# A change to a kernel

A Trainium2 kernel in raw Bass for eight cores. Each change is traced through the code before it is run; then its result is given, and at the end why.

## The inputs

The reference program's inputs, by name, type and shape, before any split over the cores:

~~~text
x: float32 [8, 128, 256]
ctx_2048: float32 [8, 128, 256]
mask_1xSxS2_ff0: float32 [1, 128, 128]
L0_xattn_Wq: float32 [256, 2048]
L0_xattn_bq: float32 [2048]
L0_xattn_Wk: float32 [256, 512]
L0_xattn_bk: float32 [512]
L0_xattn_Wv: float32 [256, 512]
L0_xattn_bv: float32 [512]
L0_xattn_Wo: float32 [2048, 256]
L0_xattn_qn_w: float32 [128]
L0_xattn_kn_w: float32 [128]
L0_ffn_gate_weight: float32 [32, 256]
L0_ffn_gate_up_proj: float32 [32, 192, 256]
L0_ffn_down_proj: float32 [32, 256, 96]
L1_xattn_wq: float32 [256, 256]
L1_xattn_bq: float32 [256]
L1_xattn_wkv: float32 [512, 256]
L1_xattn_bkv: float32 [512]
L1_xattn_wp: float32 [256, 256]
L1_xattn_bp: float32 [256]
L1_ffn_gate_w: float32 [1024, 256]
L1_ffn_gate_b: float32 [1024]
L1_ffn_val_w: float32 [1024, 256]
L1_ffn_val_b: float32 [1024]
L1_ffn_out_w: float32 [256, 1024]
L1_ffn_out_b: float32 [256]
~~~

## The kernel

This version passes the check below. Parts that the changes do not touch are left out, as marked.

~~~python
from contextlib import ExitStack
import concourse.bass as bass
from concourse import mybir
P = 128
BANK = 512
F32 = mybir.dt.float32
F32R = mybir.dt.float32r
BF16 = mybir.dt.bfloat16
ALU = mybir.AluOpType
ACT = mybir.ActivationFunctionType
AX_X = mybir.AxisListType.X
CORES = 8
B, S, D = 8, 128, 256
KC = D // P
NH0, NKV0, HD0 = 16, 4, 128
GH = NH0 // NKV0
NE, TOPK, INTER = 32, 8, 96
THRESHOLD = 0.8
EG = 4
NG = NE // EG
GW = EG * INTER
GT = GW // P
NH1 = 16
HD1 = D // NH1
HC = P // HD1
HB = 4
VW = HD1 + 1
LAST1 = D - HB * HD1
HIDDEN = 4 * D
HALF = HIDDEN // 2
QUARTER = HIDDEN // 4
POOLS = 208
QUADRANT = 32
HP = QUADRANT // HD1
HT = HIDDEN // P
RND = 12582912.0
LN_EPS, RMS_EPS = 1e-5, 1e-6
WGU = 2 * KC * GW
WDN = GT * D
WM = WGU + WDN
LEAD = 4
AHEAD = 3
SPLIT_DOWN = (1, 3, 4, 5, 6)
WHOLE_DOWN = tuple(g for g in range(NG) if g not in SPLIT_DOWN)
WARM_START, WARM_KEYS, WARM_QUERY, WARM_MAXIMA, WARM_NORM, WARM_PROBS, WARM_OUT, WARM_HIDDEN = 11, 1, 8, 1, 15, 2, 6, 15
BQ0, BV0, QN, KN, BQ1, BK1 = (slice(a, a + n) for a, n in ((0, NH0), (16, NKV0), (20, 1), (21, 1), (22, KC), (24, KC)))
COLS = 26
BV1, BP, BG, BVAL, BO = (slice(a, a + n) for a, n in (
    (0, D), (D, D), (2 * D, HIDDEN), (2 * D + HIDDEN, HIDDEN), (2 * D + 2 * HIDDEN, D)))
ROWS = 3 * D + 2 * HIDDEN
K_MADE, K_SQ, K_SUMS, K_NORM, K_SCALED, K_TURNED, K_KEPT = range(1, 8)
SIGNALS = """
x_in ctx_in cols_in mask_in bk_in wk_in wv_in gate_in wkv1_in wqp_in bias1_in wf_in0 wf_in1 wf_in2 out_stored
ident ones bk_zeroed head_mask powers key_scale
vpe1 rstd1 xn1 x1_turned x1_kept vpe2 rstd2 xn2 x2_turned x2_kept vpe3 rstd3 vpe4 rstd4
keys0 v_made v_kept
q_made q_kept q_sq ssq q_eps q_norm scores scores_read maxima exps sums_inverted probs p_turned p_kept pv o_kept y0 x1_added
logits r_max ex x_hi x_lo wgu_hi wgu_lo wdn_hi wdn_lo
# ... lines 59 to 61 left out
wsum gamma_made gamma_ready wf_raw wf_clipped wf_ready
x3_scale x3_ready x3_turned x3_kept q1_made q1_kept0 q1_kept1 s1 s1_max s1_exp p1_turned p1_kept0 p1_kept1
pv1 o1_made o1_by_127 o_ready o_turned o1_kept out1 x2_biased x3_added
x4_ready x4_turned x4_kept mm_gate mm_val gate_b_split val_biased gate_silu
h_inv h_ready0 h_ready1 hid_pool hid_dve hid_by_127 hid_turned hid_kept0 hid_kept1 ffn_out x3_biased done
chain
""".split()
def build(nc, io, out):
    with ExitStack() as ctx:
        room = ctx
        def sb(name, shape, dt=F32):
            return room.enter_context(nc.sbuf_tensor(name, shape, dt))
        psum = ctx.enter_context(nc.psum_tensor("psum", [P, 8 * BANK], F32))
        bank = [psum[:, i * BANK:(i + 1) * BANK] for i in range(8)]
        s = {n: ctx.enter_context(nc.semaphore(n)) for n in SIGNALS}
        wq_in = [ctx.enter_context(nc.semaphore(f"wq_in{g}")) for g in range(NKV0)]
        wo_in = [ctx.enter_context(nc.semaphore(f"wo_in{g}")) for g in range(NKV0)]
        wm_in = [ctx.enter_context(nc.semaphore(f"wm_in{g}")) for g in range(NG)]
# ... lines 80 to 86 left out
        wm = sb("wm", [P, NG, WM])
        wf = sb("wf", [P, 3, KC * HIDDEN])
        bias1 = sb("bias1", [P, ROWS])
        ident = sb("ident", [P, P])
        ones = sb("ones", [P, P])
        pos_half = sb("pos_half", [P, 1])
# ... lines 93 to 96 left out
        seen = sb("seen", [P, 2])
# ... lines 98 to 102 left out
        mv = sb("mv", [P, 4, 2])
        vpe = sb("vpe", [P, 4])
        rstd = sb("rstd", [P, 4])
# ... lines 106 to 151 left out
        wp_t = sb("wp_t", [P, KC, D])
        q1_bias = sb("q1_bias", [P, KC, S])
        gamma = sb("gamma", [P, 3])
        ginv = sb("ginv", [P, 3])
        w_ffn = sb("w_ffn", [P, 3, KC * HIDDEN], BF16)
        amax = sb("amax", [P, 4])
        scale = sb("scale", [P, 4])
        inv = sb("inv", [P, 4])
        low = sb("low", [P, 4])
        whole = sb("whole", [P, D])
        centred = sb("centred", [P, D])
        nmax1 = sb("nmax1", [P, NH1])
        rinv1 = sb("rinv1", [P, NH1])
        x2b = sb("x2b", [P, D])
        x3 = sb("x3", [P, D])
        x3b = sb("x3b", [P, D])
        x4_t = sb("x4_t", [P, KC, S], BF16)
        unit = sb("unit", [P, 3])
        inv_unit = sb("inv_unit", [P, 1])
        unit_hi = sb("unit_hi", [P, 1], F32R)
        v1b = sb("v1b", [P, NH1, VW])
        attention1 = ctx.enter_context(ExitStack())
        room = attention1
# ... lines 175 to 200 left out
        wp_hi = sb("wp_hi", [P, KC, D], F32R)
        wp_lo = sb("wp_lo", [P, KC, D], F32R)
        o1_127 = sb("o1_127", [P, D])
        attention1.close()
        room = ctx
        units = sb("units", [P, 3 * QUADRANT])
        units_t = sb("units_t", [3 * QUADRANT, P], F32R)
        gate_b = sb("gate_b", [3 * QUADRANT, HIDDEN], F32R)
        gate_s = sb("gate_s", [P, HIDDEN])
        val = sb("val", [P, HIDDEN])
        hid = sb("hid", [P, HIDDEN + 2])
        hid_127 = sb("hid_127", [P, HIDDEN])
        hid_rnd = sb("hid_rnd", [P, HIDDEN])
        hid_t = sb("hid_t", [P, HT, S], BF16)
        y = sb("y", [P, D])
        SA, SB, TURN, QA, QB, PT, OT, ACC = 0, 7, 2, 4, 5, 6, 3, 1
# ... lines 217 to 222 left out
        s1_bank = (bank[4], bank[5], bank[6], bank[7])
        H_BANK = (0, 4, 5, 3)
        turned_quarter = lambda i: by_head(bank[H_BANK[i]][:, 0:QUARTER], QUARTER // P)
        turned_place = lambda i: hid_t[:, i * HT // 4:(i + 1) * HT // 4, :]
        EARLY, LATE = 4, 5
        block = ctx.enter_context(nc.Block())
        def wait_kept(engine, g):
            if g in SPLIT_DOWN:
                engine.wait_ge(s["h_split"], SPLIT_DOWN.index(g) + 1)
            else:
                engine.wait_ge(s["h_kept"], WHOLE_DOWN.index(g) + 1)
        def turned_bank(g):
            return bank[0] if g >= LEAD and g % 2 == 0 else bank[TURN]
# ... lines 236 to 270 left out
        def _(pe):
            def turn(to, src, n, signal):
                for c in range(n):
                    last = nc.tensor.transpose(to[:, c * P:(c + 1) * P], src[:, c * P:(c + 1) * P], ident[:, :])
                last.then_inc(s[signal], 1)
            def keep_clock(n, to):
                for _ in range(n):
                    nc.tensor.matmul(to[:, 0:P], ones[:, :], ones[:, :], start=True, stop=True)
# ... lines 279 to 307 left out
            def turn_keys():
                pe.wait_ge(s["keys0"], K_SCALED)
                turn(bank[PT], k_scaled, NKV0, "keys0")
# ... lines 311 to 391 left out
            def weight_sizes(first, end):
                pe.wait_ge(s["wsum"], end)
                nc.tensor.matmul(bank[SB][:, first:end], ones[:, :], wsum[:, first:end], start=True, stop=True).then_inc(s["gamma_made"], 1)
# ... lines 395 to 491 left out
            def biased_scores1(c):
                for j in range(4):
                    nc.tensor.matmul(place(j, c), q1_bias[quadrant(j), c, :], kd[quadrant(j), c, :, :], start=True, stop=False)
# ... lines 495 to 547 left out
            pe.wait_ge(s["o1_kept"], 1)
            pe.wait_ge(s["wp_split"], 2)
            for part in (wp_hi, wp_lo):
                for c in range(KC):
# ... lines 552 to 554 left out
            keep_clock(WARM_NORM, bank[5])
            pe.wait_ge(s["x4_ready"], 1)
            turn(bank[TURN], whole, KC, "x4_turned")
            pe.wait_ge(s["x4_kept"], 1)
            pe.wait_ge(s["wf_ready"], 2)
            for half in range(2):
                at = slice(half * HALF, (half + 1) * HALF)
                for c in range(KC):
                    last = nc.tensor.matmul(s1_bank[2 + half], x4_t[:, c, :], w_ffn[:, 1, c * HIDDEN:][:, at],
                                            start=c == 0, stop=c == KC - 1)
                    if half == 0 and c == 0:
                        pe.wait_ge(s["x4_ready"], 2)
                        nc.tensor.transpose(bank[TURN][0:3 * QUADRANT, 0:P], units[:, :], ident[:, :]).then_inc(s["x4_turned"], 1)
                last.then_inc(s["mm_val"], 1)
                for c in range(KC):
                    nc.tensor.matmul(s1_bank[half], x4_t[:, c, :], w_ffn[:, 0, c * HIDDEN:][:, at], start=c == 0, stop=False)
                if half == 0:
                    pe.wait_ge(s["x4_kept"], 2)
                    pe.wait_ge(s["gate_b_split"], 2)
                nc.tensor.matmul(s1_bank[half], units_t[:, :], gate_b[:, at], start=False, stop=True).then_inc(s["mm_gate"], 1)
            keep_clock(WARM_HIDDEN, bank[TURN])
            for quarter, signal, n in ((0, "h_ready0", 1), (3, "h_ready1", 1), (1, "h_ready0", 2), (2, "h_ready0", 2)):
                pe.wait_ge(s[signal], n)
                turn(bank[H_BANK[quarter]], hid_rnd[:, quarter * QUARTER:(quarter + 1) * QUARTER], QUARTER // P, "hid_turned")
            pe.wait_ge(s["wf_ready"], 3)
            for i, (quarter, signal, n) in enumerate(((0, "hid_kept1", 1), (3, "hid_kept0", 1), (1, "hid_kept1", 2), (2, "hid_kept0", 2))):
                pe.wait_ge(s[signal], n)
                for r in range(HT // 4):
                    c = quarter * HT // 4 + r
                    last = nc.tensor.matmul(bank[ACC][:, 0:D], hid_t[:, c, :], w_ffn[:, 2, c * D:(c + 1) * D],
                                            start=i == 0 and r == 0, stop=i == 3 and r == HT // 4 - 1)
            last.then_inc(s["ffn_out"], 1)
        @block.vector
        def _(dve):
            steps = [0]
            def chained(ins):
                steps[0] += 1
                ins.then_inc(s["chain"], 1)
                dve.wait_ge(s["chain"], steps[0])
            def moments(n, src):
                i = n - 1
                chained(nc.vector.bn_stats(stats[:, i, :], src))
                chained(nc.vector.bn_aggr(mv[:, i, :], stats[:, i, :]))
            def variance(n):
                i = n - 1
                nc.vector.tensor_scalar(vpe[:, i:i + 1], mv[:, i, 1:2], LN_EPS, None, ALU.add).then_inc(s[f"vpe{n}"], 1)
            def normed(n, src):
                i = n - 1
                dve.wait_ge(s[f"rstd{n}"], 1)
                return nc.vector.tensor_scalar(xn[:, :], src[:, :], mv[:, i, 0:1], rstd[:, i:i + 1], ALU.subtract, ALU.mult)
            def normed_and_quantised(n, src, i, floor):
                a = amax[:, i:i + 1]
                moments(n, src)
                nc.vector.tensor_scalar(low[:, i:i + 1], mv[:, n - 1, 1:2], LN_EPS, floor ** 2, ALU.add, ALU.mult).then_inc(s[f"vpe{n}"], 1)
                ins = nc.vector.tensor_scalar(centred[:, :], src, mv[:, n - 1, 0:1], None, ALU.subtract)
                variance(n)
                chained(ins)
                chained(nc.vector.tensor_reduce(a, centred[:, :], AX_X, ALU.max, apply_absolute_value=True))
                dve.wait_ge(s[f"rstd{n}"], 1)
                chained(nc.vector.tensor_scalar(a, a, 1.0 / 127.0, low[:, i:i + 1], ALU.mult, ALU.max))
                inverse = nc.vector.reciprocal(inv[:, i:i + 1], a)
                if n == 3:
                    dve.wait_ge(s["rstd3"], 2)
                    nc.vector.tensor_scalar(scale[:, i:i + 1], a, rstd[:, n - 1:n], None, ALU.mult).then_inc(s["x3_scale"], 1)
                chained(inverse)
                return nc.vector.tensor_scalar(whole[:, :], centred[:, :], inv[:, i:i + 1], RND, ALU.mult, ALU.add)
            nc.vector.memset(ones[:, :], 1.0).then_inc(s["ones"], 1)
            nc.vector.memset(bk_row[:, :], 0.0).then_inc(s["bk_zeroed"], 1)
            dve.wait_ge(s["x_in"], 16)
            moments(1, x[:, :])
            variance(1)
            normed(1, x).then_inc(s["xn1"], 1)
            dve.wait_ge(s["cols_in"], 16)
            nc.vector.scalar_tensor_tensor(key_scale[:, :], cols[:, QN], float(HD0) ** 0.5, cols[:, KN], ALU.mult, ALU.mult
# ... lines 629 to 664 left out
            def invert_sums(g):
                dve.wait_ge(s["exps"], g + 1)
                nc.vector.reciprocal(rinv[:, heads(g)], rsum[:, heads(g)]).then_inc(s["sums_inverted"], 1)
# ... lines 668 to 721 left out
            chained(nc.vector.bn_aggr(mv[:, 1, :], stats[:, 1, :]))
            nc.vector.tensor_scalar(xn[:, :], x1[:, :], mv[:, 1, 0:1], None, ALU.subtract).then_inc(s["xn2"], 1)
            nc.vector.tensor_scalar(vpe[:, 1:2], mv[:, 1, 1:2], LN_EPS, None, ALU.add).then_inc(s["vpe2"], 1)
            def gammas(n, at):
                dve.wait_ge(s["gamma_made"], n)
                chained(nc.vector.tensor_scalar(gamma[:, at], bank[SB][:, at], 1.0 / (D * HIDDEN), 1e-5, ALU.mult, ALU.max))
                nc.vector.reciprocal(ginv[:, at], gamma[:, at]).then_inc(s["gamma_ready"], 1)
            def low_x():
                dve.wait_ge(s["x_hi"], 1)
                nc.vector.tensor_tensor(xl[:, :, :], xn_t[:, 1], xh[:, :, :].bitcast(F32), ALU.subtract).then_inc(s["x_lo"], 1)
            gammas(1, slice(0, 2))
            nc.vector.memset(r_prob[:, NE:], -1.0)
            dve.wait_ge(s["logits"], 1)
            dve.wait_ge(s["rstd2"], 1)
            chained(nc.vector.tensor_reduce(r_max[:, :], bank[TURN][:, D:D + NE], AX_X, ALU.max, negate=True))
            nc.vector.tensor_tensor(r_max[:, :], r_max[:, :], rstd[:, 1:2], ALU.mult).then_inc(s["r_max"], 1)
            dve.wait_ge(s["ex"], 1)
            chained(nc.vector.reciprocal(r_inv[:, :], r_sum[:, :]))
# ... lines 740 to 767 left out
            def clipped_wf(j):
                dve.wait_ge(s["wf_raw"], j + 1)
                nc.vector.tensor_scalar(wf[:, j, :], wf[:, j, :], RND + 1.0, RND - 1.0, ALU.min, ALU.max).then_inc(s["wf_clipped"], 1)
            def ternary_wf(j):
                dve.wait_ge(s["wf_clipped"], j + 1)
                nc.vector.tensor_scalar(w_ffn[:, j, :], wf[:, j, :], RND, None, ALU.subtract).then_inc(s["wf_ready"], 1)
# ... lines 774 to 816 left out
            gammas(2, slice(2, 3))
            dve.wait_ge(s["down"], NG)
            x2 = bank[ACC][:, 0:D]
            normed_and_quantised(3, x2, 0, 1e-8).then_inc(s["x3_ready"], 1)
            nc.vector.tensor_tensor(x2b[:, :], x2, bias1[:, BP], ALU.add).then_inc(s["x2_biased"], 1)
            dve.wait_ge(s["x3_turned"], 2)
            chained(nc.vector.tensor_copy(token_scale[:, :], bank[ACC][:, 0:S]))
# ... lines 824 to 827 left out
            def largest1(n):
                c, pair = divmod(n, 2)
                dve.wait_ge(s["s1"], c + 1)
                first = (0 if c else 4) + 2 * pair
                four = psum[:, first * BANK:(first + 2) * BANK].rearrange("p (j u k) -> p j u k", j=2, u=4)[:, :, 0:HP]
                nc.vector.tensor_reduce(nmax1[:, n * HB:(n + 1) * HB].rearrange("p (j i) -> p j i", j=2), four, AX_X, ALU.max,
                                        negate=True).then_inc(s["s1_max"], 1)
            def keep_probs1(j):
                dve.wait_ge(s["p1_turned"], j + 1)
                nc.vector.tensor_copy(p1_t[:, j, :], p1_bank[j]).then_inc(s[f"p1_kept{j % 2}"], 1)
# ... lines 838 to 845 left out
            keep_probs1(0)
            largest1(3)
            keep_probs1(1)
            ternary_wf(1)
            chained(nc.vector.memset(o1[:, D + 1:], 127.0 * 1e-8))
            keep_probs1(3)
            dve.wait_ge(s["pv1"], 3)
# ... lines 853 to 860 left out
            dve.wait_ge(s["o1_by_127"], 2)
            nc.vector.tensor_scalar(whole[:, :], o1_127[:, :], inv[:, 1:2], RND, ALU.mult, ALU.add).then_inc(s["o_ready"], 1)
            scaled = nc.vector.tensor_scalar(scale[:, 1:2], amax[:, 1:2], 1.0 / 127.0, None, ALU.mult)
            clipped_wf(2)
            chained(scaled)
            dve.wait_ge(s["out1"], 1)
            nc.vector.scalar_tensor_tensor(x3[:, :], bank[0][:, 0:D], scale[:, 1:2], x2b[:, :], ALU.mult, ALU.add
                                           ).then_inc(s["x3_added"], 1)
            dve.wait_ge(s["x3_added"], 1)
            normed_and_quantised(4, x3[:, :], 2, 1e-5 / 127.0).then_inc(s["x4_ready"], 1)
            dve.wait_ge(s["rstd4"], 2)
            for j in range(2):
                last = nc.vector.scalar_tensor_tensor(unit[:, j:j + 1], amax[:, 2:3], rstd[:, 3:4], gamma[:, j:j + 1], ALU.mult, ALU.mult)
            chained(last)
            chained(nc.vector.reciprocal(inv_unit[:, :], unit[:, 0:1]))
            dve.wait_ge(s["units_zeroed"], 1)
            chained(nc.vector.tensor_copy(unit_hi[:, :], inv_unit[:, :]))
            for row in range(2):
                nc.vector.tensor_copy(units[:, row * QUADRANT:row * QUADRANT + 1], unit_hi[:, :].bitcast(F32))
            nc.vector.tensor_tensor(units[:, 2 * QUADRANT:2 * QUADRANT + 1], inv_unit[:, :], unit_hi[:, :].bitcast(F32), ALU.subtract
                                    ).then_inc(s["x4_ready"], 1)
            chained(nc.vector.memset(hid[:, HIDDEN + 1:], 1e-5))
            halves = [slice(half * HALF, (half + 1) * HALF) for half in range(2)]
            for half in range(2):
                dve.wait_ge(s["mm_val"], half + 1)
                nc.vector.scalar_tensor_tensor(val[:, halves[half]], bank[6 + half], unit[:, 1:2], bias1[:, BVAL][:, halves[half]],
                                               ALU.mult, ALU.add).then_inc(s["val_biased"], 1)
            def hidden(half):
                dve.wait_ge(s["gate_silu"], half + 1)
                dve.wait_ge(s["val_biased"], half + 1)
                at = slice(half * HALF + POOLS, (half + 1) * HALF)
                nc.vector.tensor_tensor(hid[:, at], gate_s[:, at], val[:, at], ALU.mult).then_inc(s["hid_dve"], 1)
            largest = lambda to, src: nc.vector.tensor_reduce(to, src, AX_X, ALU.max, apply_absolute_value=True)
            hidden(0)
            dve.wait_ge(s["hid_dve"], 1)
            dve.wait_ge(s["hid_pool"], 1)
            first = largest(hid[:, HIDDEN:HIDDEN + 1], hid[:, 0:HALF])
            hidden(1)
            chained(first)
            dve.wait_ge(s["hid_dve"], 2)
            dve.wait_ge(s["hid_pool"], 2)
            chained(largest(amax[:, 3:4], hid[:, HALF:]))
            nc.vector.reciprocal(inv[:, 3:4], amax[:, 3:4]).then_inc(s["h_inv"], 1)
            dve.wait_ge(s["h_inv"], 1)
            dve.wait_ge(s["hid_by_127"], 2)
            for at in (slice(0, QUARTER), slice(QUARTER, 3 * QUARTER)):
                nc.vector.tensor_scalar(hid_rnd[:, at], hid_127[:, at], inv[:, 3:4], RND, ALU.mult, ALU.add).then_inc(s["h_ready0"], 1)
            nc.vector.tensor_scalar(unit[:, 2:3], amax[:, 3:4], gamma[:, 2:3], 1.0 / 127.0, ALU.mult, ALU.mult)
            for i, quarter in ((1, 3), (3, 2)):
                dve.wait_ge(s["hid_turned"], i + 1)
                nc.vector.tensor_scalar(turned_place(quarter), turned_quarter(quarter), RND, None, ALU.subtract).then_inc(s["hid_kept0"], 1)
            dve.wait_ge(s["ffn_out"], 1)
            dve.wait_ge(s["x3_biased"], 1)
            nc.vector.scalar_tensor_tensor(y[:, :], bank[ACC][:, 0:D], unit[:, 2:3], x3b[:, :], ALU.mult, ALU.add).then_inc(s["done"], 1)
        @block.scalar
        def _(act):
# ... lines 917 to 972 left out
            def sizes(j):
                act.wait_ge(s[f"wf_in{j}"], 16)
                act.wait_ge(s["q_made"], NKV0)
                if j == 2:
                    act.wait_ge(s["down"], 1)
                    own, src = wm[:, 0, 0:KC * HIDDEN], wf[:, j, :]
                else:
                    own, src = wq[:, j * KC:(j + 1) * KC], wf[:, j, :].rearrange("p (g c n) -> p g c n", g=KC, c=KC)
                nc.scalar.activation(own, src, ACT.Abs, accum_out=wsum[:, j:j + 1]).then_inc(s["wsum"], 1)
# ... lines 982 to 1003 left out
            def keep_hidden(g):
                act.wait_ge(s["h_turned"], g + 1)
                if g >= 2:
                    act.wait_ge(s["down"], g - 1)
                if g not in SPLIT_DOWN:
                    nc.scalar.activation(h0_t[:, g % 2, :], turned_bank(g)[:, 0:GW], ACT.Copy).then_inc(s["h_kept"], 1)
                else:
                    nc.scalar.activation(hh[:, g % 2, :], turned_bank(g)[:, 0:GW], ACT.Copy).then_inc(s["h_hi"], 1)
# ... lines 1012 to 1024 left out
            def raw_wf(j):
                act.wait_ge(s["gamma_ready"], 2 if j == 2 else 1)
                nc.scalar.activation(wf[:, j, :], wf[:, j, :], ACT.Copy, bias=RND, scale=ginv[:, j:j + 1]).then_inc(s["wf_raw"], 1)
# ... lines 1028 to 1056 left out
            keep_hidden(6)
            sizes(2)
            keep_hidden(7)
            nc.scalar.activation(seen[:, 0:1], ident[:, 0:1], ACT.Exp)
            act.wait_ge(s["down"], NG)
            nc.scalar.activation(wp_hi[:, :, :], wp_t[:, :, :], ACT.Copy).then_inc(s["wp_split"], 1)
            raw_wf(2)
            act.wait_ge(s["x3_scale"], 1)
            nc.scalar.activation(diag[:, :], ident[:, :], ACT.Copy, scale=scale[:, 0:1]).then_inc(s["x3_kept"], 1)
            act.wait_ge(s["x3_turned"], 1)
            nc.scalar.activation(x3_t[:, :, :], by_head(bank[TURN][:, 0:D], KC), ACT.Copy, bias=-RND).then_inc(s["x3_kept"], 1)
            def exps1(n):
                act.wait_ge(s["s1_max"], n + 1)
                c, pair = divmod(n, 2)
                for r in range(HB):
                    h = n * HB + r
                    src = score_bank[c][2 * pair + r // HP][:, r % HP * S:(r % HP + 1) * S]
                    last = nc.scalar.activation(prob1[:, h, :], src, ACT.Exp, bias=nmax1[:, h:h + 1])
                last.then_inc(s["s1_exp"], 1)
            for j in range(4):
                exps1(j)
            act.wait_ge(s["p1_turned"], 3)
            nc.scalar.activation(p1_t[:, 2, :], p1_bank[2], ACT.Copy).then_inc(s["p1_kept0"], 1)
            act.wait_ge(s["bias1_in"], 16)
            nc.scalar.activation(gate_b[:, :], bias1[0:3 * QUADRANT, BG], ACT.Copy).then_inc(s["gate_b_split"], 1)
            for n, at in ((1, slice(0, LAST1)), (2, slice(LAST1, D))):
                act.wait_ge(s["o1_made"], n)
                nc.scalar.activation(o1_127[:, at], o1[:, at], ACT.Copy, scale=127.0).then_inc(s["o1_by_127"], 1)
            act.wait_ge(s["o_turned"], 1)
            nc.scalar.activation(o1_t[:, :, :], by_head(bank[TURN][:, 0:D], KC), ACT.Copy, bias=-RND).then_inc(s["o1_kept"], 1)
            nc.scalar.activation(seen[:, 1:2], ident[:, 0:1], ACT.Silu)
            act.wait_ge(s["wf_clipped"], 3)
            nc.scalar.activation(w_ffn[:, 2, :], wf[:, 2, :], ACT.Copy, bias=-RND).then_inc(s["wf_ready"], 1)
            act.wait_ge(s["x4_turned"], 1)
            nc.scalar.activation(x4_t[:, :, :], by_head(bank[TURN][:, 0:D], KC), ACT.Copy, bias=-RND).then_inc(s["x4_kept"], 1)
            act.wait_ge(s["x4_turned"], 2)
            nc.scalar.activation(units_t[:, :], bank[TURN][0:3 * QUADRANT, 0:P], ACT.Copy).then_inc(s["x4_kept"], 1)
            for half in range(2):
                act.wait_ge(s["mm_gate"], half + 1)
                nc.scalar.activation(gate_s[:, half * HALF:(half + 1) * HALF], s1_bank[half], ACT.Silu, scale=unit[:, 0:1]
                                     ).then_inc(s["gate_silu"], 1)
            for half in range(2):
                at = slice(half * HALF, (half + 1) * HALF)
                act.wait_ge(s["hid_dve"], half + 1)
                act.wait_ge(s["hid_pool"], half + 1)
                nc.scalar.activation(hid_127[:, at], hid[:, at], ACT.Copy, scale=127.0).then_inc(s["hid_by_127"], 1)
            act.wait_ge(s["h_inv"], 1)
            act.wait_ge(s["hid_by_127"], 2)
            nc.scalar.activation(hid_rnd[:, 3 * QUARTER:], hid_127[:, 3 * QUARTER:], ACT.Copy, bias=RND, scale=inv[:, 3:4]
                                 ).then_inc(s["h_ready1"], 1)
            for i, quarter in ((0, 0), (2, 1)):
                act.wait_ge(s["hid_turned"], i + 1)
                nc.scalar.activation(turned_place(quarter), turned_quarter(quarter), ACT.Copy, bias=-RND).then_inc(s["hid_kept1"], 1)
        @block.gpsimd
        def _(pool):
            nc.gpsimd.memset(ident[:, :], 0.0).then_inc(s["ident"], 1)
            nc.gpsimd.memset(pos_half[:, :], 0.5).then_inc(s["powers"], 1)
            nc.gpsimd.memset(neg_half[:, :], -0.5).then_inc(s["powers"], 1)
            pool.wait_ge(s["ident"], 1)
            nc.gpsimd.affine_select(out=ident[:, :], in_=ident[:, :], compare_op=ALU.not_equal, fill=1.0,
                                    base=0, pattern=[[-1, P]], channel_multiplier=1).then_inc(s["ident"], 1)
            def inverse_std(n, count=1):
                i = n - 1
                pool.wait_ge(s[f"vpe{n}"], count)
                nc.gpsimd.tensor_tensor(rstd[:, i:i + 1], vpe[:, i:i + 1], neg_half[:, 0:1], ALU.pow).then_inc(s[f"rstd{n}"], 1)
            pool.wait_ge(s["powers"], 2)
            inverse_std(1)
            nc.gpsimd.memset(head_mask[:, :], float(HD1) ** -0.5).then_inc(s["head_mask"], 1)
            pool.wait_ge(s["head_mask"], 1)
            nc.gpsimd.affine_select(out=head_mask[:, :], in_=head_mask[:, :], compare_op=ALU.is_ge, fill=0.0,
                                    base=0, pattern=[[-HD1, HC]], channel_multiplier=1).then_inc(s["head_mask"], 1)
            pool.wait_ge(s["head_mask"], 2)
            nc.gpsimd.affine_select(out=head_mask[:, :], in_=head_mask[:, :], compare_op=ALU.is_ge, fill=0.0,
                                    base=HD1 - 1, pattern=[[HD1, HC]], channel_multiplier=-1).then_inc(s["head_mask"], 1)
            def query_norms(g):
                pool.wait_ge(s["q_eps"], g + 1)
                nc.gpsimd.tensor_tensor(q_norm[:, heads(g)], q_eps[:, heads(g)], neg_half[:, :], ALU.pow).then_inc(s["q_norm"], 1)
            def normed_probs(g):
# ... lines 1135 to 1154 left out
            pool.wait_ge(s["pair_mask"], 1)
            pool.wait_ge(s["k1_kept"], 1)
            for c in range(KC):
                spread_keys(c)
            inverse_std(2)
            pool.wait_ge(s["gate_up"], 1)
            nc.gpsimd.memset(v1b[:, :, HD1:VW], 1.0)
            pool.wait_ge(s["weighed"], NG)
            nc.gpsimd.memset(units[:, :], 0.0).then_inc(s["units_zeroed"], 1)
            pool.wait_ge(s["bias1_in"], 16)
            pool.wait_ge(s["v1_kept"], 1)
            nc.gpsimd.tensor_tensor(v1b[:, :, 0:HD1], by_head(v1[:, :], NH1), by_head(bias1[:, BV1], NH1), ALU.add).then_inc(s["v1_ready"], 1)
            def floor_and_inverse_std(n, i):
                pool.wait_ge(s[f"vpe{n}"], 1)
                nc.gpsimd.tensor_tensor(low[:, i:i + 1], low[:, i:i + 1], pos_half[:, :], ALU.pow).then_inc(s[f"rstd{n}"], 1)
                inverse_std(n, 2)
            floor_and_inverse_std(3, 0)
            pool.wait_ge(s["x3_ready"], 1)
            pool.wait_ge(s["wp_split"], 1)
            nc.gpsimd.tensor_tensor(wp_lo[:, :, :], wp_t[:, :, :], wp_hi[:, :, :].bitcast(F32), ALU.subtract).then_inc(s["wp_split"], 1)
            pool.wait_ge(s["wp_split"], 2)
            pool.wait_ge(s["gate_b_split"], 1)
            low_row = gate_b[QUADRANT:QUADRANT + 1, :]
            nc.gpsimd.tensor_tensor(low_row, bias1[QUADRANT:QUADRANT + 1, BG], low_row.bitcast(F32), ALU.subtract
                                    ).then_inc(s["gate_b_split"], 1)
            pool.wait_ge(s["gate_b_split"], 2)
            floor_and_inverse_std(4, 2)
            pool.wait_ge(s["x4_ready"], 2)
            nc.gpsimd.tensor_tensor(x3b[:, :], x3[:, :], bias1[:, BO], ALU.add).then_inc(s["x3_biased"], 1)
            for half in range(2):
                pool.wait_ge(s["gate_silu"], half + 1)
                pool.wait_ge(s["val_biased"], half + 1)
                at = slice(half * HALF, half * HALF + POOLS)
                nc.gpsimd.tensor_tensor(hid[:, at], gate_s[:, at], val[:, at], ALU.mult).then_inc(s["hid_pool"], 1)
def lay_out(i):
    import numpy as np
    a = {n: np.asarray(w) for n, w in i.items()}
    def chunked(w):
        return w.reshape(-1, P, w.shape[1]).transpose(1, 0, 2)
    wq = chunked(a["L0_xattn_Wq"]).reshape(P, KC, NKV0, GH * HD0).transpose(2, 0, 1, 3)
    cols = np.concatenate([
        a["L0_xattn_bq"].reshape(NH0, HD0).T, a["L0_xattn_bv"].reshape(NKV0, HD0).T,
        a["L0_xattn_qn_w"][:, None], a["L0_xattn_kn_w"][:, None],
        a["L1_xattn_bq"].reshape(KC, P).T, a["L1_xattn_bkv"][:D].reshape(KC, P).T], axis=1)
    gu = a["L0_ffn_gate_up_proj"]
    inner = [w.reshape(NG, GW, KC, P).transpose(0, 3, 2, 1).reshape(NG, P, KC * GW) for w in (gu[:, :INTER], gu[:, INTER:])]
    down = a["L0_ffn_down_proj"].transpose(0, 2, 1).reshape(NG, GT, P, D).transpose(0, 2, 1, 3).reshape(NG, P, GT * D)
    shared = {
        "wk0": chunked(a["L0_xattn_Wk"]), "wv0": chunked(a["L0_xattn_Wv"]), "wq": wq, "wo": chunked(a["L0_xattn_Wo"]),
        "bk": a["L0_xattn_bk"][None], "cols": cols, "mask": a["mask_1xSxS2_ff0"][0],
        "gate_t": chunked(a["L0_ffn_gate_weight"].T), "wm": np.concatenate([*inner, down], axis=2),
        "wkv1": chunked(a["L1_xattn_wkv"].T),
        "wqp": np.concatenate([w.reshape(KC, P, D) for w in (a["L1_xattn_wq"], a["L1_xattn_wp"])]).transpose(1, 0, 2),
        "gate_w": chunked(a["L1_ffn_gate_w"].T).reshape(P, -1), "val_w": chunked(a["L1_ffn_val_w"].T).reshape(P, -1),
        "out_w": chunked(a["L1_ffn_out_w"].T).reshape(P, -1),
        "bias1": np.concatenate([a["L1_xattn_bkv"][D:], a["L1_xattn_bp"], a["L1_ffn_gate_b"], a["L1_ffn_val_b"], a["L1_ffn_out_b"]]),
    }
    shared = {f"in_{n}": np.ascontiguousarray(w) for n, w in shared.items()}
    return [{**shared, "in_x": np.ascontiguousarray(a["x"][b]), "in_ctx_t": np.ascontiguousarray(chunked(a["ctx_2048"][b].T))}
            for b in range(CORES)]
def kernel(**inputs):
# ... lines 1216 to 1220 left out
    io = {n[3:]: nc.dram_tensor(n, w.shape, mybir.dt.from_np(w.dtype), kind="ExternalInput").ap() for n, w in maps[0].items()}
    out = nc.dram_tensor("out", (S, D), F32, kind="ExternalOutput").ap()
# ... lines 1223 to 1226 left out
~~~

## The check

Each version is built for the chip and then run in the instruction-level simulator with its race detector on. The run must end, and the outputs must be finite and agree with the reference within bounds. A version can fail by a data race, a semaphore race, a deadlock, NaN or inf, wrong values, a read of memory that it has not written, or a refusal by the build. The simulator fills memory that was never written with NaN and refuses most reads of bytes that still belong to an earlier tile. The race detector takes semaphore waits and drains, with what follows from them, as order. Queue order serves between TensorE's matmuls and transposes, except in the row-tile case below; on another engine it does not order a compute instruction's write after an earlier compute instruction's read, whatever the distance. It also counts as data races, when nothing orders them, two engines on one PSUM bank and 32-partition quadrant, reads included; two matmuls from different row tiles of one tiling mode into one bank and quadrant; and two Pool instructions in which different Q7 cores both read or both write the same 16 partitions, the cores being counted from each operand's start partition. A wait on an engine's compute instruction covers its earlier compute instructions. Most reads of SBUF or PSUM bytes last written under another tensor's name are refused, padding included.

## Change 1, to the kernel above

~~~diff
--- before.py
+++ after.py
@@ -29,7 +29,6 @@
 HIDDEN = 4 * D
 HALF = HIDDEN // 2
 QUARTER = HIDDEN // 4
-POOLS = 208
 QUADRANT = 32
 HP = QUADRANT // HD1
 HT = HIDDEN // P
@@ -52,7 +51,7 @@
 SIGNALS = """
 x_in ctx_in cols_in mask_in bk_in wk_in wv_in gate_in wkv1_in wqp_in bias1_in wf_in0 wf_in1 wf_in2 out_stored
 ident ones bk_zeroed head_mask powers key_scale
-vpe1 rstd1 xn1 x1_turned x1_kept vpe2 rstd2 xn2 x2_turned x2_kept vpe3 rstd3 vpe4 rstd4
+vpe1 rstd1 xn1 x1_turned x1_kept vpe2 rstd2 xn2 x2_turned x2_kept vpe3 rstd3 std4
 keys0 v_made v_kept
 q_made q_kept q_sq ssq q_eps q_norm scores scores_read maxima exps sums_inverted probs p_turned p_kept pv o_kept y0 x1_added
 logits r_max ex x_hi x_lo wgu_hi wgu_lo wdn_hi wdn_lo
@@ -62,8 +61,8 @@
 wsum gamma_made gamma_ready wf_raw wf_clipped wf_ready
 x3_scale x3_ready x3_turned x3_kept q1_made q1_kept0 q1_kept1 s1 s1_max s1_exp p1_turned p1_kept0 p1_kept1
 pv1 o1_made o1_by_127 o_ready o_turned o1_kept out1 x2_biased x3_added
-x4_ready x4_turned x4_kept mm_gate mm_val gate_b_split val_biased gate_silu
-h_inv h_ready0 h_ready1 hid_pool hid_dve hid_by_127 hid_turned hid_kept0 hid_kept1 ffn_out x3_biased done
+x4_centred x4_by_127 x4_var x4_ready x4_turned x4_kept mm_gate mm_val gate_b_split val_b_split gate_silu
+h_inv h_ready0 h_ready1 hid_dve hid_by_127 hid_turned hid_kept0 hid_kept1 ffn_out x3_biased done
 chain
 """.split()
 def build(nc, io, out):
@@ -157,9 +156,13 @@
         amax = sb("amax", [P, 4])
         scale = sb("scale", [P, 4])
         inv = sb("inv", [P, 4])
-        low = sb("low", [P, 4])
         whole = sb("whole", [P, D])
-        centred = sb("centred", [P, D])
+        centred = sb("centred", [P, D + 1])
+        by_127 = sb("by_127", [P, D])
+        squares4 = sb("squares4", [P, 2])
+        x3_sum = sb("x3_sum", [P, 1])
+        std4 = sb("std4", [P, 1])
+        ratio = sb("ratio", [P, 3])
         nmax1 = sb("nmax1", [P, NH1])
         rinv1 = sb("rinv1", [P, NH1])
         x2b = sb("x2b", [P, D])
@@ -168,7 +171,6 @@
         x4_t = sb("x4_t", [P, KC, S], BF16)
         unit = sb("unit", [P, 3])
         inv_unit = sb("inv_unit", [P, 1])
-        unit_hi = sb("unit_hi", [P, 1], F32R)
         v1b = sb("v1b", [P, NH1, VW])
         attention1 = ctx.enter_context(ExitStack())
         room = attention1
@@ -201,13 +203,13 @@
         wp_hi = sb("wp_hi", [P, KC, D], F32R)
         wp_lo = sb("wp_lo", [P, KC, D], F32R)
         o1_127 = sb("o1_127", [P, D])
+        val_b = sb("val_b", [3 * QUADRANT, HIDDEN], F32R)
         attention1.close()
         room = ctx
         units = sb("units", [P, 3 * QUADRANT])
         units_t = sb("units_t", [3 * QUADRANT, P], F32R)
         gate_b = sb("gate_b", [3 * QUADRANT, HIDDEN], F32R)
         gate_s = sb("gate_s", [P, HIDDEN])
-        val = sb("val", [P, HIDDEN])
         hid = sb("hid", [P, HIDDEN + 2])
         hid_127 = sb("hid_127", [P, HIDDEN])
         hid_rnd = sb("hid_rnd", [P, HIDDEN])
@@ -225,6 +227,8 @@
         turned_quarter = lambda i: by_head(bank[H_BANK[i]][:, 0:QUARTER], QUARTER // P)
         turned_place = lambda i: hid_t[:, i * HT // 4:(i + 1) * HT // 4, :]
         EARLY, LATE = 4, 5
+        val_row = wm[QUADRANT:QUADRANT + 1, 1, HIDDEN:2 * HIDDEN]
+        third = lambda a: a[QUADRANT:QUADRANT + 1]
         block = ctx.enter_context(nc.Block())
         def wait_kept(engine, g):
             if g in SPLIT_DOWN:
@@ -556,27 +560,26 @@
             pe.wait_ge(s["x4_ready"], 1)
             turn(bank[TURN], whole, KC, "x4_turned")
             pe.wait_ge(s["x4_kept"], 1)
-            pe.wait_ge(s["wf_ready"], 2)
+            pe.wait_ge(s["wf_ready"], 3)
             for half in range(2):
                 at = slice(half * HALF, (half + 1) * HALF)
                 for c in range(KC):
-                    last = nc.tensor.matmul(s1_bank[2 + half], x4_t[:, c, :], w_ffn[:, 1, c * HIDDEN:][:, at],
-                                            start=c == 0, stop=c == KC - 1)
-                    if half == 0 and c == 0:
-                        pe.wait_ge(s["x4_ready"], 2)
-                        nc.tensor.transpose(bank[TURN][0:3 * QUADRANT, 0:P], units[:, :], ident[:, :]).then_inc(s["x4_turned"], 1)
-                last.then_inc(s["mm_val"], 1)
+                    nc.tensor.matmul(s1_bank[half], x4_t[:, c, :], w_ffn[:, 0, c * HIDDEN:][:, at], start=c == 0, stop=False)
+                if half == 0:
+                    pe.wait_ge(s["x4_ready"], 2)
+                    nc.tensor.transpose(bank[TURN][0:3 * QUADRANT, 0:P], units[:, :], ident[:, :]).then_inc(s["x4_turned"], 1)
                 for c in range(KC):
-                    nc.tensor.matmul(s1_bank[half], x4_t[:, c, :], w_ffn[:, 0, c * HIDDEN:][:, at], start=c == 0, stop=False)
+                    nc.tensor.matmul(s1_bank[2 + half], x4_t[:, c, :], w_ffn[:, 1, c * HIDDEN:][:, at], start=c == 0, stop=False)
                 if half == 0:
                     pe.wait_ge(s["x4_kept"], 2)
                     pe.wait_ge(s["gate_b_split"], 2)
+                    pe.wait_ge(s["val_b_split"], 3)
                 nc.tensor.matmul(s1_bank[half], units_t[:, :], gate_b[:, at], start=False, stop=True).then_inc(s["mm_gate"], 1)
+                nc.tensor.matmul(s1_bank[2 + half], units_t[:, :], val_b[:, at], start=False, stop=True).then_inc(s["mm_val"], 1)
             keep_clock(WARM_HIDDEN, bank[TURN])
             for quarter, signal, n in ((0, "h_ready0", 1), (3, "h_ready1", 1), (1, "h_ready0", 2), (2, "h_ready0", 2)):
                 pe.wait_ge(s[signal], n)
                 turn(bank[H_BANK[quarter]], hid_rnd[:, quarter * QUARTER:(quarter + 1) * QUARTER], QUARTER // P, "hid_turned")
-            pe.wait_ge(s["wf_ready"], 3)
             for i, (quarter, signal, n) in enumerate(((0, "hid_kept1", 1), (3, "hid_kept0", 1), (1, "hid_kept1", 2), (2, "hid_kept0", 2))):
                 pe.wait_ge(s[signal], n)
                 for r in range(HT // 4):
@@ -602,22 +605,19 @@
                 i = n - 1
                 dve.wait_ge(s[f"rstd{n}"], 1)
                 return nc.vector.tensor_scalar(xn[:, :], src[:, :], mv[:, i, 0:1], rstd[:, i:i + 1], ALU.subtract, ALU.mult)
-            def normed_and_quantised(n, src, i, floor):
-                a = amax[:, i:i + 1]
-                moments(n, src)
-                nc.vector.tensor_scalar(low[:, i:i + 1], mv[:, n - 1, 1:2], LN_EPS, floor ** 2, ALU.add, ALU.mult).then_inc(s[f"vpe{n}"], 1)
-                ins = nc.vector.tensor_scalar(centred[:, :], src, mv[:, n - 1, 0:1], None, ALU.subtract)
-                variance(n)
+            def normed_and_quantised(src, floor):
+                a = amax[:, 0:1]
+                moments(3, src)
+                ins = nc.vector.tensor_scalar(centred[:, 0:D], src, mv[:, 2, 0:1], None, ALU.subtract)
+                variance(3)
                 chained(ins)
-                chained(nc.vector.tensor_reduce(a, centred[:, :], AX_X, ALU.max, apply_absolute_value=True))
-                dve.wait_ge(s[f"rstd{n}"], 1)
-                chained(nc.vector.tensor_scalar(a, a, 1.0 / 127.0, low[:, i:i + 1], ALU.mult, ALU.max))
-                inverse = nc.vector.reciprocal(inv[:, i:i + 1], a)
-                if n == 3:
-                    dve.wait_ge(s["rstd3"], 2)
-                    nc.vector.tensor_scalar(scale[:, i:i + 1], a, rstd[:, n - 1:n], None, ALU.mult).then_inc(s["x3_scale"], 1)
-                chained(inverse)
-                return nc.vector.tensor_scalar(whole[:, :], centred[:, :], inv[:, i:i + 1], RND, ALU.mult, ALU.add)
+                chained(nc.vector.tensor_reduce(a, centred[:, 0:D], AX_X, ALU.max, apply_absolute_value=True))
+                chained(nc.vector.tensor_scalar(a, a, 1.0 / 127.0, floor * LN_EPS ** 0.5, ALU.mult, ALU.max))
+                chained(nc.vector.reciprocal(inv[:, 0:1], a))
+                rounded = nc.vector.tensor_scalar(whole[:, :], centred[:, 0:D], inv[:, 0:1], RND, ALU.mult, ALU.add)
+                dve.wait_ge(s["rstd3"], 1)
+                nc.vector.tensor_scalar(scale[:, 0:1], a, rstd[:, 2:3], None, ALU.mult).then_inc(s["x3_scale"], 1)
+                return rounded
             nc.vector.memset(ones[:, :], 1.0).then_inc(s["ones"], 1)
             nc.vector.memset(bk_row[:, :], 0.0).then_inc(s["bk_zeroed"], 1)
             dve.wait_ge(s["x_in"], 16)
@@ -730,6 +730,9 @@
                 dve.wait_ge(s["x_hi"], 1)
                 nc.vector.tensor_tensor(xl[:, :, :], xn_t[:, 1], xh[:, :, :].bitcast(F32), ALU.subtract).then_inc(s["x_lo"], 1)
             gammas(1, slice(0, 2))
+            dve.wait_ge(s["gamma_ready"], 1)
+            nc.vector.tensor_tensor(ratio[:, 0:1], gamma[:, 0:1], ginv[:, 1:2], ALU.mult).then_inc(s["val_b_split"], 1)
+            nc.vector.tensor_scalar(ratio[:, 2:3], ginv[:, 0:1], 256.0 * 127.0, None, ALU.mult)
             nc.vector.memset(r_prob[:, NE:], -1.0)
             dve.wait_ge(s["logits"], 1)
             dve.wait_ge(s["rstd2"], 1)
@@ -817,7 +820,7 @@
             gammas(2, slice(2, 3))
             dve.wait_ge(s["down"], NG)
             x2 = bank[ACC][:, 0:D]
-            normed_and_quantised(3, x2, 0, 1e-8).then_inc(s["x3_ready"], 1)
+            normed_and_quantised(x2, 1e-8).then_inc(s["x3_ready"], 1)
             nc.vector.tensor_tensor(x2b[:, :], x2, bias1[:, BP], ALU.add).then_inc(s["x2_biased"], 1)
             dve.wait_ge(s["x3_turned"], 2)
             chained(nc.vector.tensor_copy(token_scale[:, :], bank[ACC][:, 0:S]))
@@ -846,7 +849,9 @@
             keep_probs1(0)
             largest1(3)
             keep_probs1(1)
-            ternary_wf(1)
+            clipped_wf(2)
+            nc.vector.memset(centred[:, D:], 256.0 * 1e-5 * LN_EPS ** 0.5)
+            nc.vector.scalar_tensor_tensor(ratio[:, 1:2], gamma[:, 1:2], gamma[:, 2:3], ginv[:, 0:1], ALU.mult, ALU.mult)
             chained(nc.vector.memset(o1[:, D + 1:], 127.0 * 1e-8))
             keep_probs1(3)
             dve.wait_ge(s["pv1"], 3)
@@ -861,51 +866,47 @@
             dve.wait_ge(s["o1_by_127"], 2)
             nc.vector.tensor_scalar(whole[:, :], o1_127[:, :], inv[:, 1:2], RND, ALU.mult, ALU.add).then_inc(s["o_ready"], 1)
             scaled = nc.vector.tensor_scalar(scale[:, 1:2], amax[:, 1:2], 1.0 / 127.0, None, ALU.mult)
-            clipped_wf(2)
+            ternary_wf(2)
             chained(scaled)
             dve.wait_ge(s["out1"], 1)
-            nc.vector.scalar_tensor_tensor(x3[:, :], bank[0][:, 0:D], scale[:, 1:2], x2b[:, :], ALU.mult, ALU.add
+            nc.vector.scalar_tensor_tensor(x3[:, :], bank[0][:, 0:D], scale[:, 1:2], x2b[:, :], ALU.mult, ALU.add, accum_out=x3_sum[:, :]
                                            ).then_inc(s["x3_added"], 1)
             dve.wait_ge(s["x3_added"], 1)
-            normed_and_quantised(4, x3[:, :], 2, 1e-5 / 127.0).then_inc(s["x4_ready"], 1)
-            dve.wait_ge(s["rstd4"], 2)
-            for j in range(2):
-                last = nc.vector.scalar_tensor_tensor(unit[:, j:j + 1], amax[:, 2:3], rstd[:, 3:4], gamma[:, j:j + 1], ALU.mult, ALU.mult)
-            chained(last)
-            chained(nc.vector.reciprocal(inv_unit[:, :], unit[:, 0:1]))
+            nc.vector.tensor_scalar(centred[:, 0:D], x3[:, :], 256.0, x3_sum[:, 0:1], ALU.mult, ALU.subtract).then_inc(s["x4_centred"], 1)
+            dve.wait_ge(s["x4_centred"], 1)
+            chained(nc.vector.tensor_reduce(amax[:, 2:3], centred[:, :], AX_X, ALU.max, apply_absolute_value=True))
+            chained(nc.vector.reciprocal(inv[:, 2:3], amax[:, 2:3]))
+            dve.wait_ge(s["x4_by_127"], 1)
+            nc.vector.tensor_scalar(whole[:, :], by_127[:, :], inv[:, 2:3], RND, ALU.mult, ALU.add).then_inc(s["x4_ready"], 1)
+            dve.wait_ge(s["std4"], 1)
+            chained(nc.vector.scalar_tensor_tensor(inv_unit[:, :], inv[:, 2:3], std4[:, 0:1], ratio[:, 2:3], ALU.mult, ALU.mult))
             dve.wait_ge(s["units_zeroed"], 1)
-            chained(nc.vector.tensor_copy(unit_hi[:, :], inv_unit[:, :]))
-            for row in range(2):
-                nc.vector.tensor_copy(units[:, row * QUADRANT:row * QUADRANT + 1], unit_hi[:, :].bitcast(F32))
-            nc.vector.tensor_tensor(units[:, 2 * QUADRANT:2 * QUADRANT + 1], inv_unit[:, :], unit_hi[:, :].bitcast(F32), ALU.subtract
+            high = units[:, 0:2 * QUADRANT].rearrange("p (r q) -> p r q", r=2)[:, :, 0]
+            chained(nc.vector.tensor_copy(high.bitcast(F32R), inv_unit[:, :].broadcast_to([P, 2])))
+            nc.vector.reciprocal(unit[:, 0:1], inv_unit[:, :])
+            nc.vector.tensor_tensor(units[:, 2 * QUADRANT:2 * QUADRANT + 1], inv_unit[:, :], units[:, 0:1], ALU.subtract
                                     ).then_inc(s["x4_ready"], 1)
-            chained(nc.vector.memset(hid[:, HIDDEN + 1:], 1e-5))
-            halves = [slice(half * HALF, (half + 1) * HALF) for half in range(2)]
-            for half in range(2):
-                dve.wait_ge(s["mm_val"], half + 1)
-                nc.vector.scalar_tensor_tensor(val[:, halves[half]], bank[6 + half], unit[:, 1:2], bias1[:, BVAL][:, halves[half]],
-                                               ALU.mult, ALU.add).then_inc(s["val_biased"], 1)
+            chained(nc.vector.tensor_scalar(hid[:, HIDDEN + 1:], inv_unit[:, :], ratio[:, 0:1], 1e-5, ALU.mult, ALU.mult))
             def hidden(half):
                 dve.wait_ge(s["gate_silu"], half + 1)
-                dve.wait_ge(s["val_biased"], half + 1)
-                at = slice(half * HALF + POOLS, (half + 1) * HALF)
-                nc.vector.tensor_tensor(hid[:, at], gate_s[:, at], val[:, at], ALU.mult).then_inc(s["hid_dve"], 1)
+                dve.wait_ge(s["mm_val"], half + 1)
+                at = slice(half * HALF, (half + 1) * HALF)
+                nc.vector.tensor_tensor(hid[:, at], gate_s[:, at], s1_bank[2 + half], ALU.mult).then_inc(s["hid_dve"], 1)
             largest = lambda to, src: nc.vector.tensor_reduce(to, src, AX_X, ALU.max, apply_absolute_value=True)
             hidden(0)
             dve.wait_ge(s["hid_dve"], 1)
-            dve.wait_ge(s["hid_pool"], 1)
             first = largest(hid[:, HIDDEN:HIDDEN + 1], hid[:, 0:HALF])
             hidden(1)
             chained(first)
             dve.wait_ge(s["hid_dve"], 2)
-            dve.wait_ge(s["hid_pool"], 2)
             chained(largest(amax[:, 3:4], hid[:, HALF:]))
             nc.vector.reciprocal(inv[:, 3:4], amax[:, 3:4]).then_inc(s["h_inv"], 1)
             dve.wait_ge(s["h_inv"], 1)
             dve.wait_ge(s["hid_by_127"], 2)
             for at in (slice(0, QUARTER), slice(QUARTER, 3 * QUARTER)):
                 nc.vector.tensor_scalar(hid_rnd[:, at], hid_127[:, at], inv[:, 3:4], RND, ALU.mult, ALU.add).then_inc(s["h_ready0"], 1)
-            nc.vector.tensor_scalar(unit[:, 2:3], amax[:, 3:4], gamma[:, 2:3], 1.0 / 127.0, ALU.mult, ALU.mult)
+            chained(nc.vector.scalar_tensor_tensor(unit[:, 1:2], amax[:, 3:4], unit[:, 0:1], ratio[:, 1:2], ALU.mult, ALU.mult))
+            nc.vector.tensor_scalar(unit[:, 2:3], unit[:, 1:2], 1.0 / 127.0, None, ALU.mult)
             for i, quarter in ((1, 3), (3, 2)):
                 dve.wait_ge(s["hid_turned"], i + 1)
                 nc.vector.tensor_scalar(turned_place(quarter), turned_quarter(quarter), RND, None, ALU.subtract).then_inc(s["hid_kept0"], 1)
@@ -1057,14 +1058,18 @@
             keep_hidden(6)
             sizes(2)
             keep_hidden(7)
+            act.wait_ge(s["bias1_in"], 16)
+            nc.scalar.activation(gate_b[:, :], bias1[0:3 * QUADRANT, BG], ACT.Copy).then_inc(s["gate_b_split"], 1)
+            raw_wf(2)
             nc.scalar.activation(seen[:, 0:1], ident[:, 0:1], ACT.Exp)
-            act.wait_ge(s["down"], NG)
-            nc.scalar.activation(wp_hi[:, :, :], wp_t[:, :, :], ACT.Copy).then_inc(s["wp_split"], 1)
-            raw_wf(2)
             act.wait_ge(s["x3_scale"], 1)
             nc.scalar.activation(diag[:, :], ident[:, :], ACT.Copy, scale=scale[:, 0:1]).then_inc(s["x3_kept"], 1)
             act.wait_ge(s["x3_turned"], 1)
             nc.scalar.activation(x3_t[:, :, :], by_head(bank[TURN][:, 0:D], KC), ACT.Copy, bias=-RND).then_inc(s["x3_kept"], 1)
+            act.wait_ge(s["down"], NG)
+            nc.scalar.activation(wp_hi[:, :, :], wp_t[:, :, :], ACT.Copy).then_inc(s["wp_split"], 1)
+            act.wait_ge(s["val_b_split"], 1)
+            nc.scalar.activation(val_b[:, :], bias1[0:3 * QUADRANT, BVAL], ACT.Copy, scale=ratio[0:3 * QUADRANT, 0:1]).then_inc(s["val_b_split"], 1)
             def exps1(n):
                 act.wait_ge(s["s1_max"], n + 1)
                 c, pair = divmod(n, 2)
@@ -1077,16 +1082,19 @@
                 exps1(j)
             act.wait_ge(s["p1_turned"], 3)
             nc.scalar.activation(p1_t[:, 2, :], p1_bank[2], ACT.Copy).then_inc(s["p1_kept0"], 1)
-            act.wait_ge(s["bias1_in"], 16)
-            nc.scalar.activation(gate_b[:, :], bias1[0:3 * QUADRANT, BG], ACT.Copy).then_inc(s["gate_b_split"], 1)
+            act.wait_ge(s["wf_clipped"], 2)
+            nc.scalar.activation(w_ffn[:, 1, :], wf[:, 1, :], ACT.Copy, bias=-RND).then_inc(s["wf_ready"], 1)
             for n, at in ((1, slice(0, LAST1)), (2, slice(LAST1, D))):
                 act.wait_ge(s["o1_made"], n)
                 nc.scalar.activation(o1_127[:, at], o1[:, at], ACT.Copy, scale=127.0).then_inc(s["o1_by_127"], 1)
             act.wait_ge(s["o_turned"], 1)
             nc.scalar.activation(o1_t[:, :, :], by_head(bank[TURN][:, 0:D], KC), ACT.Copy, bias=-RND).then_inc(s["o1_kept"], 1)
             nc.scalar.activation(seen[:, 1:2], ident[:, 0:1], ACT.Silu)
-            act.wait_ge(s["wf_clipped"], 3)
-            nc.scalar.activation(w_ffn[:, 2, :], wf[:, 2, :], ACT.Copy, bias=-RND).then_inc(s["wf_ready"], 1)
+            act.wait_ge(s["x4_centred"], 1)
+            nc.scalar.activation(by_127[:, :], centred[:, 0:D], ACT.Copy, scale=127.0).then_inc(s["x4_by_127"], 1)
+            nc.scalar.activation(hid_127[:, 0:D], centred[:, 0:D], ACT.Square, accum_out=squares4[:, 0:1]).then_inc(s["x4_var"], 1)
+            act.wait_ge(s["x4_var"], 1)
+            nc.scalar.activation(squares4[:, 1:2], squares4[:, 0:1], ACT.Copy, bias=LN_EPS, scale=256.0 ** -3).then_inc(s["x4_var"], 1)
             act.wait_ge(s["x4_turned"], 1)
             nc.scalar.activation(x4_t[:, :, :], by_head(bank[TURN][:, 0:D], KC), ACT.Copy, bias=-RND).then_inc(s["x4_kept"], 1)
             act.wait_ge(s["x4_turned"], 2)
@@ -1098,7 +1106,6 @@
             for half in range(2):
                 at = slice(half * HALF, (half + 1) * HALF)
                 act.wait_ge(s["hid_dve"], half + 1)
-                act.wait_ge(s["hid_pool"], half + 1)
                 nc.scalar.activation(hid_127[:, at], hid[:, at], ACT.Copy, scale=127.0).then_inc(s["hid_by_127"], 1)
             act.wait_ge(s["h_inv"], 1)
             act.wait_ge(s["hid_by_127"], 2)
@@ -1115,9 +1122,9 @@
             pool.wait_ge(s["ident"], 1)
             nc.gpsimd.affine_select(out=ident[:, :], in_=ident[:, :], compare_op=ALU.not_equal, fill=1.0,
                                     base=0, pattern=[[-1, P]], channel_multiplier=1).then_inc(s["ident"], 1)
-            def inverse_std(n, count=1):
+            def inverse_std(n):
                 i = n - 1
-                pool.wait_ge(s[f"vpe{n}"], count)
+                pool.wait_ge(s[f"vpe{n}"], 1)
                 nc.gpsimd.tensor_tensor(rstd[:, i:i + 1], vpe[:, i:i + 1], neg_half[:, 0:1], ALU.pow).then_inc(s[f"rstd{n}"], 1)
             pool.wait_ge(s["powers"], 2)
             inverse_std(1)
@@ -1164,11 +1171,7 @@
             pool.wait_ge(s["bias1_in"], 16)
             pool.wait_ge(s["v1_kept"], 1)
             nc.gpsimd.tensor_tensor(v1b[:, :, 0:HD1], by_head(v1[:, :], NH1), by_head(bias1[:, BV1], NH1), ALU.add).then_inc(s["v1_ready"], 1)
-            def floor_and_inverse_std(n, i):
-                pool.wait_ge(s[f"vpe{n}"], 1)
-                nc.gpsimd.tensor_tensor(low[:, i:i + 1], low[:, i:i + 1], pos_half[:, :], ALU.pow).then_inc(s[f"rstd{n}"], 1)
-                inverse_std(n, 2)
-            floor_and_inverse_std(3, 0)
+            inverse_std(3)
             pool.wait_ge(s["x3_ready"], 1)
             pool.wait_ge(s["wp_split"], 1)
             nc.gpsimd.tensor_tensor(wp_lo[:, :, :], wp_t[:, :, :], wp_hi[:, :, :].bitcast(F32), ALU.subtract).then_inc(s["wp_split"], 1)
@@ -1178,14 +1181,15 @@
             nc.gpsimd.tensor_tensor(low_row, bias1[QUADRANT:QUADRANT + 1, BG], low_row.bitcast(F32), ALU.subtract
                                     ).then_inc(s["gate_b_split"], 1)
             pool.wait_ge(s["gate_b_split"], 2)
-            floor_and_inverse_std(4, 2)
+            pool.wait_ge(s["val_b_split"], 2)
+            nc.gpsimd.tensor_scalar(val_row, third(bias1)[:, BVAL], third(ratio)[:, 0:1], None, ALU.mult).then_inc(s["gate_b_split"], 1)
+            pool.wait_ge(s["gate_b_split"], 3)
+            nc.gpsimd.tensor_tensor(third(val_b), val_row, third(val_b).bitcast(F32), ALU.subtract).then_inc(s["val_b_split"], 1)
+            pool.wait_ge(s["val_b_split"], 3)
+            pool.wait_ge(s["x4_var"], 2)
+            nc.gpsimd.tensor_tensor(std4[:, :], squares4[:, 1:2], pos_half[:, :], ALU.pow).then_inc(s["std4"], 1)
             pool.wait_ge(s["x4_ready"], 2)
             nc.gpsimd.tensor_tensor(x3b[:, :], x3[:, :], bias1[:, BO], ALU.add).then_inc(s["x3_biased"], 1)
-            for half in range(2):
-                pool.wait_ge(s["gate_silu"], half + 1)
-                pool.wait_ge(s["val_biased"], half + 1)
-                at = slice(half * HALF, half * HALF + POOLS)
-                nc.gpsimd.tensor_tensor(hid[:, at], gate_s[:, at], val[:, at], ALU.mult).then_inc(s["hid_pool"], 1)
 def lay_out(i):
     import numpy as np
     a = {n: np.asarray(w) for n, w in i.items()}
~~~

### Trace

1. The diff, in order.
- `POOLS` goes. `rstd4`, `vpe4`, `val_biased` and `hid_pool` go. `std4`, `x4_centred`, `x4_by_127`, `x4_var` and `val_b_split` come.
- Buffers: `low`, `unit_hi` and `val` go. `by_127`, `squares4`, `x3_sum`, `std4` and `ratio` come, and `centred` grows by one column. `val_b` joins the `attention1` stack. `val_row` aliases `wm[32:33, 1, 1024:2048]`.
- PE: waits `wf_ready` 3; gate matmuls first, value bias by matmul into banks 6 and 7, `mm_val` afterwards.
- DVE: new `normed_and_quantised`, `ratio`, `clipped_wf(2)` and `ternary_wf(2)` moved, x4 by sum, new units, `hidden` over whole halves, new final scale.
- ACT: `gate_b` copy and `raw_wf(2)` earlier, `wp_hi` later, `val_b`, ternary of matrix 1, `by_127`, squares.
- Pool: one power for n=3, value low row, `std4`, no hidden product.

2. Does the algebra hold? `centred` = 256·x3 − sum = 256(x−mean). The square sum is 256²·256·var, so `scale=256.0 ** -3` gives var, and `bias=LN_EPS` completes it. Power 0.5 gives std. `inv_unit` = (1/(256·max))·std·256·127/gamma0 = 127·std/(max·gamma0), the inverse of the old `unit[:, 0:1]`. `by_127` times `inv[:, 2:3]` gives 127·c/max. This closes. The floors now use sqrt(eps), which matters only for nearly constant rows.

3. Value scaling: `hid` now holds hid/unit1, with unit1 = unit0·gamma1/gamma0. The bias in that scale is b·(gamma0/gamma1)·inv_unit, which is `ratio[:, 0:1]` times the units row. The floor 1e-5·inv_unit·ratio0 matches. The last scale is amax·unit0·(gamma1·gamma2/gamma0)/127, as written. Values agree.

4. Bias rows: `units` columns 0 and 32 hold the high part, 64 the low part. `val_b` row 0 is high, row 32 becomes `val_row - high`, row 64 is high. The sum is hi·hi + hi·lo + lo·hi. The other rows have zero units and finite `val_b`, since ACT writes all 96 partitions. Complete.

5. Who orders `val_b_split`? DVE 1 after `gamma_ready` 1; ACT waits 1, writes, 2; Pool waits 2, writes row 32, 3; PE waits 3. Each increment needs the preceding one. `gate_b_split`: ACT 1, Pool 2, Pool waits 2, then `val_row` makes 3, which Pool awaits. PE's wait for 2 can be met only after the low row. No ambiguity.

6. Is `val_row` free? WM = 1536+768 = 2304, so 1024:2048 fits. Pool has passed `x3_ready`, after `down` NG, so the expert matmuls of group 1 and what fed them are ordered. `sizes(2)` writes group 0, not 1. All operands of the two Pool instructions on `val_row` start at partition 32 and lie in SBUF.

7. `wf_ready`: `ternary_wf(0)` lies outside the changed lines. ACT waits `wf_clipped` 2 for matrix 1; DVE waits 3 for matrix 2. PE waits for all three, so order between the two does not matter. `clipped_wf(2)` waits `wf_raw` 3; `raw_wf(2)` waits `gamma_ready` 2, which follows `wsum` 3 through PE and DVE. That chain also closes the in-place overwrite after the read in `sizes(2)`. The removed `wf_ready` 3 wait before the output matmuls is covered by the earlier one.

8. Deadlock at x4? DVE needs `x4_by_127`; ACT gives it after `x4_centred`. DVE then gives `x4_ready` 1 and waits `std4`; ACT's second `x4_var` comes before its `x4_turned` wait; Pool gives `std4` before waiting `x4_ready` 2. PE turns `whole`, issues gate matmuls, then waits `x4_ready` 2. No cycle. In x3, Pool gives `rstd3` before waiting `x3_ready`. ACT's later `wp_hi` depends on `x3_turned`, which does not need it; PE needs `wp_split` 2 only after `o1_kept`.

9. DVE hazards. `centred[:, D:]` and `ratio[:, 1:2]` precede `chained(memset o1)`, whose wait covers them. `ratio[:, 2:3]` precedes many chained instructions. `x3_sum` is read after `x3_added`. `high` is chained before `units[:, 0:1]` is read. `unit[:, 0:1]` is issued before the instruction raising `x4_ready` to 2; ACT's SiLU follows it through PE, and a later chained wait covers DVE's own read. `unit[:, 1:2]` is chained. `rounded` reads `centred` in x3, and later chained waits precede the x4 rewrite. `whole` was read by PE before `out1`. Closed.

10. PSUM: `hidden` reads bank 6 or 7 after `mm_val`, with only one PSUM input, which VectorE allows. At half 1 PE writes banks 5 and 7 while ACT reads 4 and DVE reads 6. The Trainium skill's PSUM page makes simultaneous use of one bank × quadrant an error; these are different banks. The units transpose in bank 2 follows `x4_kept` 1, and `keep_clock` follows `x4_kept` 2. The later turn into bank 4 or 5 follows `h_ready` and hence SiLU. The value group opens with `start` at c=0 and closes with the bias matmul; no other group opens in its bank.

11. Space reuse: does `val_b` lie under a tensor written before PE reads it? After `attention1.close()`, unpadded sizes are 384, 512, 4096, 4096, 4104, 4096: `hid_127` ends at 17288 from the stack's base. `hid_rnd` and later tensors are written after `mm_val` 2, so may overlap safely. `val_b` is last in `attention1`, behind `wp_hi`, `wp_lo` and `o1_127` (5120 bytes) and 26 omitted lines. If the score and probability buffers sit there, as 16 heads × 128 and four 512-wide blocks suggest (about 16384 bytes in fp32), it starts past 21504. The declarations are not shown, so this is probable, not proved.

12. Does the earlier `gate_b` copy hit a live `attention1` tensor? It occupies about bytes 896 to 4992 from that base. Pool already zeroes `units`, at the base, after `weighed` NG and before attention 1 begins, and those zeros must survive. That indicates that the base holds buffers dead by then. Whether this extends to 4992 rests on omitted lines; nothing printed shows a live overlap. `keep_hidden(7)` places ACT behind PE's earlier work.

13. `hid_127[:, 0:D]` as square scratch: ACT writes it after `x4_centred`, after `out1`, so the attention reads are finished. The later `hid_127` write follows the `x4_var` waits. `Square` fits any table set as a cheap function; the scalar-engine page of the Trainium skill lists it with a budget of 1 ULP.

14. Space: about 1 KiB persistent and 4 KiB in the stack are added, while `val` leaves the later phase; the total cannot be formed. The lines of `attend1`, `dequantised_wqp` and `spread_keys` are left out and not guessed at.

15. Weighing: counts, algebra, banks and chains close. The riskiest access is the early `gate_b` write into the reused stack, with `val_b` under later tensors next. The early `units` memset and the sizes before `val_b` speak for both being safe; `keep_hidden(7)` orders the first. The forecast is a pass, with the hidden layout as the main doubt.

Verdict before the run: it passes the check (chance of passing: 69 in 100).

### Result

The version passed the check.

## Why change 1 passed

A near version failed with a data race:

~~~text
RaceCondition: Serialization hazard (Pool instruction with Q7 core 0 reading SBUF partitions 32-47 then Pool instruction with Q7 core 2 reading SBUF partitions 32-47): the earlier instruction is Pool instruction #34 and engine Pool is only synchronized with Pool instructions through #33 when the current instruction issues; two Q7 cores both reading, or both writing, the same 16 SBUF partitions at the same time can corrupt data and hang the Pool engine (seen on trn2 hardware). Make the Pool engine wait for the earlier instruction's completion before it issues the current one.
Earlier instruction:
[cut]
~~~

From that version to this one:

~~~diff
--- before.py
+++ after.py
@@ -1181,8 +1181,10 @@
             nc.gpsimd.tensor_tensor(low_row, bias1[QUADRANT:QUADRANT + 1, BG], low_row.bitcast(F32), ALU.subtract
                                     ).then_inc(s["gate_b_split"], 1)
+            pool.wait_ge(s["gate_b_split"], 2)
             pool.wait_ge(s["val_b_split"], 2)
             nc.gpsimd.tensor_scalar(val_row, third(bias1)[:, BVAL], third(ratio)[:, 0:1], None, ALU.mult).then_inc(s["gate_b_split"], 1)
             pool.wait_ge(s["gate_b_split"], 3)
             nc.gpsimd.tensor_tensor(third(val_b), val_row, third(val_b).bitcast(F32), ALU.subtract).then_inc(s["val_b_split"], 1)
+            pool.wait_ge(s["val_b_split"], 3)
             pool.wait_ge(s["x4_var"], 2)
             nc.gpsimd.tensor_tensor(std4[:, :], squares4[:, 1:2], pos_half[:, :], ALU.pow).then_inc(s["std4"], 1)
~~~

The easiest place to break is on Pool, between `nc.gpsimd.tensor_tensor(third(val_b), ...)` and the `std4` power. The first has operands that start at partition 32, so its Q7 core 0 serves partitions 32-47. The power reads `squares4[:, 1:2]` from partition 0, so there core 2 serves them. Both read those partitions.

`pool.wait_ge(s["val_b_split"], 3)` waits for the first to complete before the power issues. `x4_var` cannot replace it: ACT raises it from `centred` and `squares4`, without needing Pool's `third(val_b)` write. PE's wait for `val_b_split` 3 holds PE, not Pool.

The near version lacks this wait. Its message puts core 0 first, then core 2, on partitions 32-47, with Pool synchronized through #33. `gate_b_split` 3 covers the `val_row` product, so #33 is likely that product, #34 the `val_b` subtraction and the later instruction the `std4` power; the instruction text is cut.

The other added wait, `gate_b_split` 2, stands between two instructions that both start at partition 32, where the core split is the same. The message does not point at it, and its removal alone is not run.

The deciding rule, two Q7 cores both reading the same 16 partitions with no completion wait, comes from the check and the message. The start-partition counting is a settled fact.

The trace in hindsight. The forecast was right. It was reached without the decisive risk: no step compares the Q7 cores of the subtraction at partition 32 with those of the power at partition 0. Step 5 follows `val_b_split` to 3 for PE but leaves out Pool's own wait for 3. Step 6 notes the start at partition 32 without comparing it with the next instruction's start. Step 15 ranks the `gate_b` write as riskiest.

Steps 11 and 12 rest on left-out `attention1` declarations and a guessed 16384 bytes. The pass settles those two overlaps for the simulator, and the space doubt of step 14 for the build; nothing on a chip was run.

To carry over. When a change adds Pool instructions on a slice that starts at partition 32 beside ones that start at 0, map each operand's Q7 cores from its start and find a Pool wait that covers the earlier instruction's completion (on it or on a later Pool compute instruction), or an explicit drain; another engine's semaphore serves only if it depends on one of these instructions.
